# A change to a kernel

A Trainium2 kernel in raw Bass. Each change is traced through the code before it is run; then its result is given, and at the end why.

## The inputs

The reference program's inputs, by name, type and shape:

~~~text
x: float32 [8, 100, 512]
ctx_1024: float32 [8, 722, 512]
L0_xattn_Wq: float32 [512, 512]
L0_xattn_bq: float32 [512]
L0_xattn_Wk: float32 [512, 512]
L0_xattn_bk: float32 [512]
L0_xattn_Wv: float32 [512, 512]
L0_xattn_bv: float32 [512]
L0_xattn_Wo: float32 [512, 512]
L0_xattn_bo: float32 [512]
L0_ffn_theta: float32 [512, 512]
L0_ffn_phi: float32 [512, 512]
L0_ffn_theta_noise: float32 [512, 512]
L0_ffn_phi_noise: float32 [512, 512]
~~~

## The kernel

This version passes the check below.

~~~python
from contextlib import ExitStack
import concourse.bass as bass
from concourse import mybir
F32 = mybir.dt.float32
BF16 = mybir.dt.bfloat16
I32 = mybir.dt.int32
ALU = mybir.AluOpType
ACT = mybir.ActivationFunctionType
AX = mybir.AxisListType.X
P = 128
TWO_PI = 6.283185307179586
TWO_PI_HI = 6.28125
TWO_PI_LO = TWO_PI - TWO_PI_HI
ROUND = 1.5 * 2.0 ** 23
PI_BELOW = 3.1415925
LN_EPS = 1e-5
SUM_TOL = 1e-5
TOP = 40
PIECES = 12
NEWTON_MAX = 28
LOWEST = -3.0e38
class Ring:
    def __init__(self, per_pass):
        self.n, self.per_pass, self.passes = 0, per_pass, 0
    def take(self):
        n = self.n
        self.n += 1
        return n % 2, n, n + self.passes * self.per_pass if self.per_pass else n
def build_kernel(nc, x, ctx_in, Wq, bq, Wk, bk, Wv, bv, Wo, bo, theta, phi, theta_noise, phi_noise, out):
    B, L, D = x.shape
    N = ctx_in.shape[1]
    H = 16
    DH = D // H
    DC = D // P
    G = H // DC
    NC = -(-N // P)
    LAST = N - (NC - 1) * P
    HALF = N // 2
    TH = NC // 2 * L
    SCALE = float(DH) ** -0.5
    NCAND = 8 * PIECES
    cuts = [N * i // PIECES for i in range(PIECES + 1)]
    USES = H + 1 + NC // 2 + 1 + 1 + NC // 2 + 1 + DC
    assert D == DC * P and H == DC * G and N == 2 * HALF and NC % 2 == 0 and USES % 2 == 0
    es = ExitStack()
    with es:
        def sb(name, shape, dt=F32):
            return es.enter_context(nc.sbuf_tensor(name, shape, dt))
        def sem(name):
            return es.enter_context(nc.semaphore(name))
        wq, wk, wv, wo = (sb(n, [P, DC, D]) for n in ("wq", "wk", "wv", "wo"))
        wcos, wsin = sb("wcos", [P, DC, D]), sb("wsin", [P, DC, D])
        ctx_nat = sb("ctx_nat", [P, NC, D])
        ctxT = sb("ctxT", [P, DC, NC * P])
        kT = sb("kT", [P, DC, N])
        v = sb("v", [P, NC, D])
        S = sb("S", [P, H, NC * P])
        pT = sb("pT", [P, G, NC * L])
        qz = sb("qz", [P, DC, G, L])
        q_raw = sb("q_raw", [P, DC, L])
        aT = sb("aT", [P, DC, L])
        xT, x2T = sb("xT", [P, DC, L]), sb("x2T", [P, DC, L])
        ident = sb("ident", [P, P])
        ones = sb("ones", [P, 1])
        bk_c, bq_c, bv_c = sb("bk_c", [P, DC]), sb("bq_c", [P, DC]), sb("bv_c", [P, DC])
        bo_b = sb("bo_b", [L, D])
        xq, xr, xn, x1, x2n, att = (sb(n, [L, D]) for n in ("xq", "xr", "xn", "x1", "x2n", "att"))
        sq = sb("sq", [L, 2, D])
        cand = sb("cand", [L, G, NCAND])
        top = sb("top", [L, G, TOP])
        topz, csum, gk = (sb(n, [L, G, TOP]) for n in ("topz", "csum", "gk"))
        chain0, inv_k = sb("chain0", [L, G, TOP]), sb("inv_k", [L, G, TOP])
        g_max = sb("g_max", [L, G])
        neg_tau = sb("neg_tau", [L, H])
        row_sum = sb("row_sum", [L, H])
        flag = sb("flag", [L, G])
        flag_i = sb("flag_i", [1, G], I32)
        again = sb("again", [P, 32])
        againT = sb("againT", [P, 32])
        again_m = sb("again_m", [P, 1])
        again_i = sb("again_i", [P, 1], I32)
        count, inv_count, total, delta = (sb(n, [L, 1]) for n in ("count", "inv_count", "total", "delta"))
        eps_t = sb("eps_t", [L, 1])
        eps_c = eps_t[:, :]
        scratch = sb("scratch", [L, N], BF16)
        st1, mv1, sd1 = sb("st1", [L, 6]), sb("mv1", [L, 2]), sb("sd1", [L, 2])
        st2, mv2, sd2 = sb("st2", [L, 6]), sb("mv2", [L, 2]), sb("sd2", [L, 2])
        work = es.enter_context(nc.psum_tensor("work", [P, 2, 2, 512], F32))
        tps = es.enter_context(nc.psum_tensor("tps", [P, 2, 512], F32))
        mix_bank = es.enter_context(nc.psum_tensor("mix_bank", [P, 512], F32))
        flag_bank = es.enter_context(nc.psum_tensor("flag_bank", [P, 512], F32))
        mix_ps, flag_ps = mix_bank[:, 0:L], flag_bank[0:1, 0:G]
        in_ctx, in_xq, in_xr = sem("in_ctx"), sem("in_xq"), sem("in_xr")
        in_wk, in_wq, in_wv, in_wo = sem("in_wk"), sem("in_wq"), sem("in_wv"), sem("in_wo")
        in_bias, in_angle = sem("in_bias"), sem("in_angle")
        stored, store_seen = sem("stored"), sem("store_seen")
        pad_zero, ident0, const_ready, bq_scaled = (sem("pad_zero"), sem("ident0"), sem("const_ready"), sem("bq_scaled"))
        dve_const, angle_step = sem("dve_const"), sem("angle_step")
        angle_ready, ffn_w = sem("angle_ready"), sem("ffn_w")
        work_full = sem("work_full")
        xT_ready, q_raw_ready, qz_ready = (sem(n) for n in ("xT_ready", "q_raw_ready", "qz_ready"))
        ctxT_ready, k_ready, v_ready = sem("ctxT_ready"), sem("k_ready"), sem("v_ready")
        s_ready, tau_ready, relu_done = sem("s_ready"), sem("tau_ready"), sem("relu_done")
        flag_ready, flag_sum, verified = sem("flag_ready"), sem("flag_sum"), sem("verified")
        pT_full, pT_ready, mix_full, mix_read = (sem(n) for n in ("pT_full", "pT_ready", "mix_full", "mix_read"))
        att_ready, x1_ready, res_ready = (sem(n) for n in ("att_ready", "x1_ready", "res_ready"))
        find, tau_step, check_step, fix = sem("find"), sem("tau_step"), sem("check_step"), sem("fix")
        scores_seen = sem("scores_seen")
        ln1_stat, ln1_sd, ln1_step, xn_ready = (sem(n) for n in ("ln1_stat", "ln1_sd", "ln1_step", "xn_ready"))
        ln2_stat, ln2_sd, ln2_step, x2n_ready = (sem(n) for n in ("ln2_stat", "ln2_sd", "ln2_step", "x2n_ready"))
        x2T_ready, sq_ready, sqsum_ready, root_ready, y_ready = (
            sem(n) for n in ("x2T_ready", "sq_ready", "sqsum_ready", "root_ready", "y_ready"))
        block = es.enter_context(nc.Block())
        def passes(eng, one_pass, ring=None):
            one_pass(0, True, False)
            if ring:
                ring.passes = 0
                start = ring.n
            with eng.Fori(1, B - 1) as b:
                if ring:
                    ring.passes = b - 1
                one_pass(b, False, False)
            if ring:
                ring.passes = 0
                assert ring.n - start == ring.per_pass
                ring.n = start + (B - 2) * ring.per_pass
            one_pass(B - 1, False, True)
        @block.sync
        def _(sp):
            def load_ctx(b):
                sp.wait_ge(ctxT_ready, NC // 2 * b)
                src = ctx_in[bass.ds(b, 1), :, :]
                sp.dma_start(ctx_nat[:, 0:NC - 1, :],
                             src[:, 0:(NC - 1) * P, :].rearrange("a (c p) d -> p (a c) d", p=P)).then_inc(in_ctx, 16)
                sp.dma_start(ctx_nat[0:LAST, NC - 1, :],
                             src[:, (NC - 1) * P:N, :].rearrange("a p d -> p (a d)")).then_inc(in_ctx, 16)
            def load_x(buf, b, done):
                sp.dma_start(buf[:, :], x[bass.ds(b, 1), :, :].rearrange("a l d -> l (a d)")).then_inc(done, 16)
            def weight(dst, src, done):
                sp.dma_start(dst, src.rearrange("(c p) n -> p c n", p=P)).then_inc(done, 16)
            load_x(xq, 0, in_xq)
            sp.wait_ge(pad_zero, 1)
            load_ctx(0)
            for dst, src in ((bq_c, bq), (bk_c, bk), (bv_c, bv)):
                sp.dma_start(dst[:, :], src.rearrange("(m p) -> p m", p=P),
                             allow_slow_non_contiguous=True).then_inc(in_bias, 16)
            sp.dma_start(bo_b[:, :], bo.rearrange("(a n) -> a n", a=1).broadcast_to([L, D])).then_inc(in_bias, 16)
            weight(wq[:, :, :], Wq, in_wq)
            weight(wk[:, :, :], Wk, in_wk)
            weight(wcos[:, :, :], theta, in_angle)
            weight(v[:, 0:DC, :], theta_noise, in_angle)
            weight(wsin[:, :, :], phi, in_angle)
            weight(wo[:, :, :], Wo, in_wo)
            weight(wv[:, :, :], Wv, in_wv)
            sp.wait_ge(angle_step, 1)
            weight(v[:, 0:DC, :], phi_noise, in_angle)
            def one_pass(b, first, last):
                if not last:
                    sp.wait_ge(xn_ready, b + 1)
                    load_x(xq, b + 1, in_xq)
                if first:
                    load_x(xr, 0, in_xr)
                else:
                    sp.wait_ge(x1_ready, b)
                    load_x(xr, b, in_xr)
                if not last:
                    load_ctx(b + 1)
                if not first:
                    store(b - 1)
                    sp.wait_ge(stored, 16 * b)
                    sp.sem_inc(store_seen, 1)
            def store(b):
                sp.wait_ge(y_ready, b + 1)
                sp.dma_start(out[bass.ds(b, 1), :, :].rearrange("a l d -> l (a d)"), att[:, :]).then_inc(stored, 16)
            passes(sp, one_pass)
            store(B - 1)
            sp.wait_ge(stored, 16 * B)
        @block.gpsimd
        def _(pool):
            pool.memset(ctx_nat[64:P, NC - 1, :], 0.0).then_inc(pad_zero, 1)
            pool.wait_ge(pad_zero, 1)
            pool.memset(S[:, :, N:NC * P], 0.0).then_inc(pad_zero, 1)
            pool.wait_ge(pad_zero, 2)
            pool.memset(ident[:, :], 0.0).then_inc(ident0, 1)
            pool.wait_ge(ident0, 1)
            pool.affine_select(out=ident[:, :], in_=ident[:, :], compare_op=ALU.not_equal, fill=1.0,
                               base=0, pattern=[[-1, P]], channel_multiplier=1).then_inc(const_ready, 1)
            pool.wait_ge(const_ready, 1)
            pool.memset(ones[:, :], 1.0).then_inc(const_ready, 1)
            pool.wait_ge(const_ready, 2)
            pool.memset(qz[:, :, :, :], 0.0).then_inc(const_ready, 1)
            pool.wait_ge(const_ready, 3)
            pool.wait_ge(in_bias, 64)
            pool.tensor_scalar(bq_c[:, :], bq_c[:, :], SCALE, None, ALU.mult).then_inc(bq_scaled, 1)
            pool.wait_ge(bq_scaled, 1)
            def pad_q(b):
                pool.wait_ge(q_raw_ready, b + 1)
                for j in range(G):
                    r = slice(DH * j, DH * (j + 1))
                    pool.tensor_tensor(qz[r, :, j, :], q_raw[r, :, :],
                                       bq_c[r, :].rearrange("p (m a) -> p m a", a=1).broadcast_to([DH, DC, L]),
                                       ALU.add).then_inc(qz_ready, 1)
                    pool.wait_ge(qz_ready, G * b + j + 1)
            def residual(b):
                pool.wait_ge(in_xr, 16 * (b + 1))
                pool.tensor_tensor(xr[:, :], xr[:, :], bo_b[:, :], ALU.add).then_inc(res_ready, 1)
                pool.wait_ge(res_ready, b + 1)
            pad_q(0)
            def one_pass(b, first, last):
                if not first:
                    pass
                if not last:
                    residual(b)
                    pad_q(b + 1)
                else:
                    residual(b)
            passes(pool, one_pass)
        @block.tensor
        def _(pe):
            ring = Ring(USES)
            def take():
                return work[:, ring.take()[0], :, :]
            def transpose_x(src, psum):
                for c in range(DC):
                    last = nc.tensor.transpose(psum[:, c * L:(c + 1) * L], src[:, c * P:(c + 1) * P], ident[0:L, 0:L])
                return last
            def project(psum, lhs, w):
                for c in range(DC):
                    last = nc.tensor.matmul(psum, lhs(c), w(c), start=(c == 0), stop=(c == DC - 1))
                return last
            def q_of(b):
                pe.wait_ge(xT_ready, b + 1)
                pe.wait_ge(v_ready, NC // 2 * b)
                buf = take()
                for m in range(DC):
                    last = project(buf[:, 0, m * L:(m + 1) * L],
                                   lambda c: wq[:, c, m * P:(m + 1) * P], lambda c: xT[:, c, :])
                last.then_inc(work_full, 1)
            def transpose_ctx(b, x2T_before):
                pe.wait_ge(in_ctx, 32 * (b + 1))
                for i in range(NC // 2):
                    if i == 0:
                        pe.wait_ge(x2T_ready, x2T_before)
                    elif i == 1:
                        pe.wait_ge(q_raw_ready, b + 1)
                    else:
                        pe.wait_ge(ctxT_ready, NC // 2 * b + i - 1)
                    buf = take()
                    for j in range(2):
                        for c in range(DC):
                            last = nc.tensor.transpose(buf[:, j, c * P:(c + 1) * P],
                                                       ctx_nat[:, 2 * i + j, c * P:(c + 1) * P], ident[:, :])
                    last.then_inc(work_full, 1)
            def k_of(b, m, squares_before):
                if m == 0:
                    pe.wait_ge(ctxT_ready, NC // 2 * (b + 1))
                elif m == 1:
                    pe.wait_ge(sq_ready, squares_before)
                else:
                    pe.wait_ge(k_ready, DC * b + m - 1)
                buf = take()
                for half in range(2):
                    last = project(buf[:, half, 0:HALF], lambda c: wk[:, c, m * P:(m + 1) * P],
                                   lambda c: ctxT[:, c, half * HALF:(half + 1) * HALF])
                last.then_inc(work_full, 1)
            def v_of(b, i, first, last_pass):
                if i == 0:
                    pe.wait_ge(s_ready, H * (b + 1))
                elif i == 1:
                    if not first:
                        pe.wait_ge(att_ready, b)
                    if not last_pass:
                        pe.wait_ge(xT_ready, b + 2)
                else:
                    pe.wait_ge(v_ready, NC // 2 * b + i - 1)
                buf = take()
                for j in range(2):
                    kc = 2 * i + j
                    last = project(buf[:, j, :], lambda c: ctxT[:, c, kc * P:(kc + 1) * P], lambda c: wv[:, c, :])
                last.then_inc(work_full, 1)
            def scores(b, h):
                if h == 0:
                    pe.wait_ge(k_ready, DC * (b + 1))
                elif h >= 2:
                    pe.wait_ge(s_ready, H * b + h - 1)
                buf = take()
                for half in range(2):
                    last = nc.tensor.matmul(buf[0:L, half, 0:HALF], qz[:, h // G, h % G, :],
                                            kT[:, h // G, half * HALF:(half + 1) * HALF], start=True, stop=True)
                last.then_inc(work_full, 1)
            def transpose_p(b, g):
                pe.wait_ge(verified, DC * b + g + 1)
                for i in range(2 * G):
                    h, half = G * g + i // 2, i % 2
                    if i >= 2:
                        pe.wait_ge(pT_ready, 2 * H * b + 2 * G * g + i - 1)
                    for c in range(NC // 2):
                        kc = half * NC // 2 + c
                        last = nc.tensor.transpose(tps[:, half, c * L:(c + 1) * L],
                                                   S[0:L, h, kc * P:(kc + 1) * P], ident[0:L, 0:L])
                    last.then_inc(pT_full, 1)
            def mix(b, g):
                pe.wait_ge(pT_ready, 2 * (H * b + G * (g + 1)))
                if g == 0:
                    pe.wait_ge(v_ready, NC // 2 * (b + 1))
                else:
                    pe.wait_ge(mix_read, DC * b + g)
                for kc in range(NC):
                    for j in range(G):
                        h = G * g + j
                        last = nc.tensor.matmul(mix_ps[DH * j:DH * (j + 1), :], v[:, kc, DH * h:DH * (h + 1)],
                                                pT[:, j, kc * L:(kc + 1) * L],
                                                start=(kc == 0), stop=(kc == NC - 1))
                last.then_inc(mix_full, 1)
            def sum_flags(b, g):
                pe.wait_ge(flag_ready, DC * b + g + 1)
                nc.tensor.matmul(flag_ps, ones[0:L, :], flag[:, :], start=True, stop=True).then_inc(flag_sum, 1)
            def o_of(b, buf):
                pe.wait_ge(mix_read, DC * (b + 1))
                return project(buf[0:L, 0, :], lambda c: aT[:, c, :], lambda c: wo[:, c, :])
            def xT_of(b, buf):
                pe.wait_ge(xn_ready, b + 1)
                return transpose_x(xn, buf[:, 1, :])
            def x2T_of(b, sem_before, value):
                pe.wait_ge(sem_before, value)
                pe.wait_ge(x2n_ready, b + 1)
                transpose_x(x2n, take()[:, 0, :]).then_inc(work_full, 1)
            def ffn_of(b, sem_before, value):
                pe.wait_ge(sem_before, value)
                pe.wait_ge(x2T_ready, b + 1)
                buf = take()
                project(buf[0:L, 0, :], lambda c: x2T[:, c, :], lambda c: wcos[:, c, :])
                project(buf[0:L, 1, :], lambda c: x2T[:, c, :], lambda c: wsin[:, c, :]).then_inc(work_full, 1)
            pe.wait_ge(const_ready, 3)
            xT_of(0, take()).then_inc(work_full, 1)
            pe.wait_ge(in_wq, 16)
            q_of(0)
            transpose_ctx(0, 0)
            pe.wait_ge(in_wk, 16)
            for m in range(DC):
                k_of(0, m, 0)
            pe.wait_ge(in_wo, 16)
            pe.wait_ge(in_wv, 16)
            def one_pass(b, first, last):
                pe.wait_ge(qz_ready, G * (b + 1))
                for g in range(DC):
                    if not first:
                        transpose_p(b - 1, g)
                        if g == 0:
                            sum_flags(b - 1, DC - 1)
                        mix(b - 1, g)
                    for j in range(G):
                        scores(b, G * g + j)
                pe.wait_ge(s_ready, H * (b + 1) - 1)
                buf = take()
                if not first:
                    end = o_of(b - 1, buf)
                if not last:
                    end = xT_of(b + 1, buf)
                end.then_inc(work_full, 1)
                for i in range(NC // 2):
                    v_of(b, i, first, last)
                sum_flags(b, 0)
                if not first:
                    x2T_of(b - 1, v_ready, NC // 2 * b + 2)
                if not last:
                    q_of(b + 1)
                sum_flags(b, 1)
                if not last:
                    transpose_ctx(b + 1, 0 if first else b)
                if not first:
                    pe.wait_ge(ffn_w, 2)
                    if last:
                        ffn_of(b - 1, v_ready, NC // 2 * (b + 1))
                    else:
                        ffn_of(b - 1, ctxT_ready, NC // 2 * (b + 1) + 2)
                if not last:
                    k_of(b + 1, 0, 0)
                    k_of(b + 1, 1, 0 if first else b)
                sum_flags(b, 2)
                if not last:
                    k_of(b + 1, 2, 0)
                    k_of(b + 1, 3, 0)
            passes(pe, one_pass, ring)
            b = B - 1
            for g in range(DC):
                transpose_p(b, g)
                if g == 0:
                    sum_flags(b, DC - 1)
                mix(b, g)
            pe.wait_ge(x2T_ready, b)
            o_of(b, take()).then_inc(work_full, 1)
            x2T_of(b, sq_ready, b)
            ffn_of(b, att_ready, b + 1)
        @block.scalar
        def _(act):
            ring = Ring(USES)
            def empty():
                slot, n, count_now = ring.take()
                act.wait_ge(work_full, count_now + 1)
                return work[:, slot, :, :]
            def copy(dst, src, **kw):
                return nc.scalar.activation(dst, src, ACT.Copy, **kw)
            def q_of(b):
                copy(q_raw[:, :, :], empty()[:, 0, 0:DC * L].rearrange("p (m l) -> p m l", m=DC),
                     scale=SCALE).then_inc(q_raw_ready, 1)
            def ctxT_of(b, i):
                dst = ctxT[:, :, 2 * i * P:2 * (i + 1) * P].rearrange("p c (j k) -> p j c k", j=2)
                src = empty()
                for j in range(2):
                    last = copy(dst[:, j, :, :], src[:, j, :].rearrange("p (c k) -> p c k", c=DC))
                last.then_inc(ctxT_ready, 1)
            def k_of(b, m):
                nc.scalar.activation(kT[:, m, :].rearrange("p (a n) -> p a n", a=2), empty()[:, :, 0:HALF],
                                     ACT.Identity, bias=bk_c[:, m:m + 1]).then_inc(k_ready, 1)
            def v_of(b, i):
                copy(v[:, 2 * i:2 * i + 2, :], empty()[:, :, :]).then_inc(v_ready, 1)
            def s_of(b, h):
                copy(S[0:L, h, 0:N].rearrange("p (a n) -> p a n", a=2),
                     empty()[0:L, :, 0:HALF]).then_inc(s_ready, 1)
            def relu(b, h):
                if h % G == 0:
                    act.wait_ge(tau_ready, DC * b + h // G + 1)
                nc.scalar.activation(S[0:L, h, 0:N], S[0:L, h, 0:N], ACT.Relu, bias=neg_tau[:, h:h + 1],
                                     accum_out=row_sum[:, h:h + 1]).then_inc(relu_done, 1)
            def pT_of(b, g):
                if g > 0:
                    act.wait_ge(mix_full, DC * b + g)
                for i in range(2 * G):
                    act.wait_ge(pT_full, 2 * H * b + 2 * G * g + i + 1)
                    copy(pT[:, i // 2, i % 2 * TH:(i % 2 + 1) * TH], tps[:, i % 2, 0:TH]).then_inc(pT_ready, 1)
            def mix_of(b, g):
                act.wait_ge(mix_full, DC * b + g + 1)
                nc.scalar.activation(aT[:, g, :], mix_ps, ACT.Identity, bias=bv_c[:, g:g + 1]).then_inc(mix_read, 1)
            def ln_sd(b, mv, sd, stat, done):
                act.wait_ge(stat, b + 1)
                nc.scalar.activation(sd[:, 0:1], mv[:, 1:2], ACT.Sqrt, bias=eps_c).then_inc(done, 1)
            def squares(b):
                nc.scalar.activation(sq[:, :, :], empty()[0:L, :, :], ACT.Square).then_inc(sq_ready, 1)
            def root(b):
                act.wait_ge(sqsum_ready, b + 1)
                nc.scalar.activation(sq[:, 0, :], sq[:, 1, :], ACT.Sqrt).then_inc(root_ready, 1)
            def x2T_of(b):
                copy(x2T[:, :, :], empty()[:, 0, 0:DC * L].rearrange("p (m l) -> p m l", m=DC))\
                    .then_inc(x2T_ready, 1)
            def sines(i, buf):
                act.wait_ge(angle_ready, i + 1)
                nc.scalar.activation(buf[:, :, :], buf[:, :, :], ACT.Sin).then_inc(ffn_w, 1)
            act.wait_ge(dve_const, 3)
            ln_sd(0, mv1, sd1, ln1_stat, ln1_sd)
            copy(xT[:, :, :], empty()[:, 1, 0:DC * L].rearrange("p (m l) -> p m l", m=DC))\
                .then_inc(xT_ready, 1)
            q_of(0)
            for i in range(NC // 2):
                ctxT_of(0, i)
            act.wait_ge(in_bias, 64)
            for m in range(DC):
                k_of(0, m)
            def one_pass(b, first, last):
                for g in range(DC):
                    if not first:
                        pT_of(b - 1, g)
                        mix_of(b - 1, g)
                    for j in range(G):
                        s_of(b, G * g + j)
                        if g == DC - 1:
                            relu(b, j)
                    if g == 1 and not last:
                        ln_sd(b + 1, mv1, sd1, ln1_stat, ln1_sd)
                src = empty()
                if not first:
                    if last:
                        act.wait_ge(stored, 16 * (b - 1))
                    copy(att[:, :], src[0:L, 0, :]).then_inc(att_ready, 1)
                if not last:
                    copy(xT[:, :, :], src[:, 1, 0:DC * L].rearrange("p (m l) -> p m l", m=DC)).then_inc(xT_ready, 1)
                relu(b, G)
                if first:
                    act.wait_ge(angle_step, 9)
                v_of(b, 0)
                relu(b, G + 1)
                v_of(b, 1)
                if first:
                    sines(0, wcos)
                    sines(1, wsin)
                else:
                    ln_sd(b - 1, mv2, sd2, ln2_stat, ln2_sd)
                relu(b, G + 2)
                v_of(b, 2)
                relu(b, G + 3)
                if not first:
                    x2T_of(b - 1)
                relu(b, 2 * G)
                if not last:
                    q_of(b + 1)
                relu(b, 2 * G + 1)
                if not last:
                    ctxT_of(b + 1, 0)
                relu(b, 2 * G + 2)
                if not last:
                    ctxT_of(b + 1, 1)
                relu(b, 2 * G + 3)
                if not last:
                    ctxT_of(b + 1, 2)
                if not first:
                    squares(b - 1)
                for m in range(DC):
                    if not last:
                        k_of(b + 1, m)
                    relu(b, 3 * G + m)
                    if m == 1 and not first:
                        root(b - 1)
            passes(act, one_pass, ring)
            b = B - 1
            for g in range(DC):
                pT_of(b, g)
                mix_of(b, g)
            act.wait_ge(stored, 16 * (B - 1))
            copy(att[:, :], empty()[0:L, 0, :]).then_inc(att_ready, 1)
            ln_sd(b, mv2, sd2, ln2_stat, ln2_sd)
            x2T_of(b)
            squares(b)
            root(b)
        @block.vector
        def _(dve):
            FIND = G + G * (2 * TOP // 8 - 1)
            def layer_norm(b, src, in_wait, stats, mv, sd, dst, stat, sd_done, step, done):
                dve.sem_clear(step)
                in_wait()
                nc.vector.bn_stats(stats[:, :], src[:, :]).then_inc(step, 1)
                dve.wait_ge(step, 1)
                nc.vector.bn_aggr(mv[:, :], stats[:, :]).then_inc(stat, 1)
                dve.wait_ge(sd_done, b + 1)
                nc.vector.reciprocal(sd[:, 1:2], sd[:, 0:1]).then_inc(step, 1)
                dve.wait_ge(step, 2)
                nc.vector.tensor_scalar(dst[:, :], src[:, :], mv[:, 0:1], sd[:, 1:2],
                                        ALU.subtract, ALU.mult).then_inc(done, 1)
            def ln1(b):
                layer_norm(b, xq, lambda: dve.wait_ge(in_xq, 16 * (b + 1)), st1, mv1, sd1, xn,
                           ln1_stat, ln1_sd, ln1_step, xn_ready)
            def thresholds(b, g):
                base = step = 0
                dve.wait_ge(s_ready, H * b + G * (g + 1))
                dve.sem_inc(scores_seen, 1)
                dve.sem_clear(find)
                dve.sem_clear(tau_step)
                for j in range(G):
                    h = G * g + j
                    for i in range(PIECES):
                        last = nc.vector.max(cand[:, j, 8 * i:8 * i + 8], S[0:L, h, cuts[i]:cuts[i + 1]])
                    last.then_inc(find, 1)
                n = G
                for r in range(TOP // 8):
                    for j in range(G):
                        dve.wait_ge(find, base + n - G + j + 1)
                        nc.vector.max(top[:, j, 8 * r:8 * r + 8], cand[:, j, :]).then_inc(find, 1)
                    n += G
                    if r < TOP // 8 - 1:
                        for j in range(G):
                            dve.wait_ge(find, base + n - G + j + 1)
                            nc.vector.match_replace(cand[:, j, :], top[:, j, 8 * r:8 * r + 8], cand[:, j, :],
                                                    LOWEST).then_inc(find, 1)
                        n += G
                assert n == FIND
                dve.wait_ge(find, base + FIND)
                nc.vector.tensor_tensor(topz[:, :, :], top[:, :, :], top[:, :, 0:1].broadcast_to([L, G, TOP]),
                                        ALU.subtract).then_inc(tau_step, 1)
                dve.wait_ge(tau_step, step + 1)
                flat = lambda t: t[:, :, :].rearrange("p g k -> p (g k)")
                nc.vector.tensor_tensor_scan(flat(csum), flat(chain0), flat(topz), 0.0,
                                             ALU.mult, ALU.add).then_inc(tau_step, 1)
                dve.wait_ge(tau_step, step + 2)
                nc.vector.scalar_tensor_tensor(flat(gk), flat(csum), -1.0, flat(inv_k),
                                               ALU.add, ALU.mult).then_inc(tau_step, 1)
                dve.wait_ge(tau_step, step + 3)
                nc.vector.reduce_max(g_max[:, :], gk[:, :, :], AX).then_inc(tau_step, 1)
                dve.wait_ge(tau_step, step + 4)
                nc.vector.scalar_tensor_tensor(neg_tau[:, G * g:G * (g + 1)], g_max[:, :], -1.0, top[:, :, 0],
                                               ALU.mult, ALU.subtract).then_inc(tau_ready, 1)
            def newton(h, n):
                p = S[0:L, h, 0:N]
                nc.vector.tensor_scalar(scratch[:, :], p, 0.0, None, ALU.is_gt, ALU.add,
                                        accum_out=count[:, :]).then_inc(fix, 1)
                dve.wait_ge(fix, n + 1)
                nc.vector.tensor_scalar(scratch[:, :], p, 1.0, None, ALU.mult, ALU.add,
                                        accum_out=total[:, :]).then_inc(fix, 1)
                nc.vector.reciprocal(inv_count[:, :], count[:, :]).then_inc(fix, 1)
                dve.wait_ge(fix, n + 3)
                nc.vector.scalar_tensor_tensor(delta[:, :], total[:, :], -1.0, inv_count[:, :],
                                               ALU.add, ALU.mult).then_inc(fix, 1)
                dve.wait_ge(fix, n + 4)
                nc.vector.tensor_scalar(delta[:, :], delta[:, :], 0.0, None, ALU.max).then_inc(fix, 1)
                dve.wait_ge(fix, n + 5)
                nc.vector.tensor_scalar(p, p, delta[:, :], 0.0, ALU.subtract, ALU.max).then_inc(fix, 1)
                dve.wait_ge(fix, n + 6)
                return n + 6
            def refine(h):
                dve.sem_clear(fix)
                n = newton(h, 0)
                n = newton(h, n)
                nc.vector.tensor_scalar(scratch[:, :], S[0:L, h, 0:N], 1.0, None, ALU.mult, ALU.add,
                                        accum_out=total[:, :]).then_inc(fix, 1)
                dve.wait_ge(fix, n + 1)
                nc.vector.tensor_scalar(again[0:L, 0:1], total[:, :], 1.0 + SUM_TOL, None, ALU.is_gt).then_inc(fix, 1)
                dve.wait_ge(fix, n + 2)
                nc.vector.transpose(againT[:, :], again[:, :]).then_inc(fix, 1)
                dve.wait_ge(fix, n + 3)
                nc.vector.reduce_max(again_m[:, :], againT[:, :], AX).then_inc(fix, 1)
                dve.wait_ge(fix, n + 4)
                nc.vector.tensor_copy(again_i[:, :], again_m[:, :]).then_inc(fix, 1)
                dve.wait_ge(fix, n + 5)
                left = [dve.value_load(again_i[32 * q:32 * q + 1, 0:1], min_val=0, max_val=1) for q in range(P // 32)]
                with dve.If(left[0] + left[1] + left[2] + left[3] > 0):
                    with dve.Fori(0, NEWTON_MAX) as _:
                        dve.sem_clear(fix)
                        newton(h, 0)
            def mark(b, g):
                dve.wait_ge(relu_done, H * b + G * (g + 1))
                nc.vector.tensor_scalar(flag[:, :], row_sum[:, G * g:G * (g + 1)], 1.0 + SUM_TOL, None,
                                        ALU.is_gt).then_inc(flag_ready, 1)
            def settle(b, g):
                dve.sem_clear(check_step)
                dve.wait_ge(flag_sum, DC * b + g + 1)
                nc.vector.tensor_copy(flag_i[:, :], flag_ps).then_inc(check_step, 1)
                dve.wait_ge(check_step, 1)
                for j in range(G):
                    rows_left = dve.value_load(flag_i[0:1, j:j + 1], min_val=0, max_val=L)
                    with dve.If(rows_left > 0):
                        refine(G * g + j)
                dve.sem_inc(verified, 1)
            def check(b, g):
                mark(b, g)
                settle(b, g)
            def tail1(b):
                def x1_of():
                    dve.wait_ge(att_ready, b + 1)
                    dve.wait_ge(res_ready, b + 1)
                    nc.vector.tensor_tensor(x1[:, :], att[:, :], xr[:, :], ALU.add).then_inc(x1_ready, 1)
                    dve.wait_ge(x1_ready, b + 1)
                layer_norm(b, x1, x1_of, st2, mv2, sd2, x2n, ln2_stat, ln2_sd, ln2_step, x2n_ready)
            def tail2(b):
                dve.wait_ge(sq_ready, b + 1)
                nc.vector.tensor_tensor(sq[:, 1, :], sq[:, 0, :], sq[:, 1, :], ALU.add).then_inc(sqsum_ready, 1)
                dve.wait_ge(root_ready, b + 1)
                nc.vector.tensor_tensor(att[:, :], x1[:, :], sq[:, 0, :], ALU.add).then_inc(y_ready, 1)
            def angles(i, w, shift):
                n = [4 * i]
                turns = pT[:, :, :].rearrange("p g n -> p (g n)")[:, 0:DC * D].rearrange("p (c n) -> p c n", c=DC)
                def link(ins):
                    ins.then_inc(angle_step, 1)
                    n[0] += 1
                    dve.wait_ge(angle_step, n[0])
                n[0] = 8 * i
                link(nc.vector.tensor_tensor(w[:, :, :], w[:, :, :], v[:, 0:DC, :], ALU.add))
                link(nc.vector.tensor_scalar(turns, w[:, :, :], shift, 1.0 / TWO_PI, ALU.add, ALU.mult))
                link(nc.vector.tensor_scalar(turns, turns, ROUND, None, ALU.add))
                link(nc.vector.tensor_scalar(turns, turns, ROUND, None, ALU.subtract))
                link(nc.vector.scalar_tensor_tensor(w[:, :, :], turns, -TWO_PI_HI, w[:, :, :], ALU.mult, ALU.add))
                link(nc.vector.scalar_tensor_tensor(w[:, :, :], turns, -TWO_PI_LO, w[:, :, :], ALU.mult, ALU.add))
                link(nc.vector.tensor_scalar(w[:, :, :], w[:, :, :], shift, PI_BELOW, ALU.add, ALU.min))
                link(nc.vector.tensor_scalar(w[:, :, :], w[:, :, :], -PI_BELOW, None, ALU.max))
                dve.sem_inc(angle_ready, 1)
            nc.vector.memset(chain0[:, :, 1:TOP], 1.0)
            nc.vector.memset(chain0[:, :, 0:1], 0.0)
            nc.vector.memset(again[:, :], 0.0)
            for k in range(TOP):
                last = nc.vector.memset(inv_k[:, :, k:k + 1], 1.0 / (k + 1))
            last.then_inc(dve_const, 1)
            nc.vector.memset(eps_c, LN_EPS).then_inc(dve_const, 2)
            dve.wait_ge(dve_const, 3)
            ln1(0)
            dve.wait_ge(in_angle, 48)
            angles(0, wcos, TWO_PI / 4)
            dve.wait_ge(in_angle, 64)
            angles(1, wsin, 0.0)
            def one_pass(b, first, last):
                if not first:
                    check(b - 1, DC - 1)
                thresholds(b, 0)
                if not last:
                    ln1(b + 1)
                thresholds(b, 1)
                check(b, 0)
                thresholds(b, 2)
                if not first:
                    tail1(b - 1)
                check(b, 1)
                thresholds(b, 3)
                check(b, 2)
                if not first:
                    tail2(b - 1)
            passes(dve, one_pass)
            check(B - 1, DC - 1)
            tail1(B - 1)
            tail2(B - 1)
_INS = ["x", "ctx_1024", "L0_xattn_Wq", "L0_xattn_bq", "L0_xattn_Wk", "L0_xattn_bk", "L0_xattn_Wv", "L0_xattn_bv",
        "L0_xattn_Wo", "L0_xattn_bo", "L0_ffn_theta", "L0_ffn_phi", "L0_ffn_theta_noise", "L0_ffn_phi_noise"]
def kernel(**inputs):
    import numpy as np
    import concourse.bacc as bacc
    from concourse.bass_utils import run_bass_kernel_spmd
    nc = bacc.Bacc("TRN2", target_bir_lowering=False, num_devices=1)
    arrays, args = {}, []
    for name in _INS:
        a = np.ascontiguousarray(inputs[name])
        arrays[f"in_{name}"] = a
        args.append(nc.dram_tensor(f"in_{name}", a.shape, mybir.dt.from_np(a.dtype), kind="ExternalInput").ap())
    args.append(nc.dram_tensor("out_y", inputs["x"].shape, F32, kind="ExternalOutput").ap())
    build_kernel(nc, *args)
    r = run_bass_kernel_spmd(nc, [arrays], core_ids=[0])
    return r.results[0]["out_y"]
~~~

## The check

Each version is built for the chip and then run in the instruction-level simulator with its race detector on. The run must end, and the outputs must be finite and agree with the reference within bounds. A version can fail by a data race, a semaphore race, a deadlock, NaN or inf, wrong values, a read of memory that it has not written, or a refusal by the build. The simulator fills memory that was never written with NaN and refuses most reads of bytes that still belong to an earlier tile.

## Change 1, to the kernel above

~~~diff
--- before.py
+++ after.py
@@ -73,8 +73,8 @@
         g_max = sb("g_max", [L, G])
         neg_tau = sb("neg_tau", [L, H])
         row_sum = sb("row_sum", [L, H])
-        flag = sb("flag", [L, G])
-        flag_i = sb("flag_i", [1, G], I32)
+        flag = sb("flag", [L, G + 1])
+        flag_i = sb("flag_i", [1, G + 1], I32)
         again = sb("again", [P, 32])
         againT = sb("againT", [P, 32])
         again_m = sb("again_m", [P, 1])
@@ -89,7 +89,7 @@
         tps = es.enter_context(nc.psum_tensor("tps", [P, 2, 512], F32))
         mix_bank = es.enter_context(nc.psum_tensor("mix_bank", [P, 512], F32))
         flag_bank = es.enter_context(nc.psum_tensor("flag_bank", [P, 512], F32))
-        mix_ps, flag_ps = mix_bank[:, 0:L], flag_bank[0:1, 0:G]
+        mix_ps, flag_ps = mix_bank[:, 0:L], flag_bank[0:1, 0:G + 1]
         in_ctx, in_xq, in_xr = sem("in_ctx"), sem("in_xq"), sem("in_xr")
         in_wk, in_wq, in_wv, in_wo = sem("in_wk"), sem("in_wq"), sem("in_wv"), sem("in_wo")
         in_bias, in_angle = sem("in_bias"), sem("in_angle")
@@ -288,12 +288,13 @@
                     last = nc.tensor.matmul(buf[0:L, half, 0:HALF], qz[:, h // G, h % G, :],
                                             kT[:, h // G, half * HALF:(half + 1) * HALF], start=True, stop=True)
                 last.then_inc(work_full, 1)
-            def transpose_p(b, g):
-                pe.wait_ge(verified, DC * b + g + 1)
-                for i in range(2 * G):
-                    h, half = G * g + i // 2, i % 2
-                    if i >= 2:
-                        pe.wait_ge(pT_ready, 2 * H * b + 2 * G * g + i - 1)
+            def transpose_p(b, g, j):
+                if j == 0:
+                    pe.wait_ge(verified, DC * b + g + 1)
+                h = G * g + j
+                for half in range(2):
+                    if j > 0:
+                        pe.wait_ge(pT_ready, 2 * (H * b + h) + half - 1)
                     for c in range(NC // 2):
                         kc = half * NC // 2 + c
                         last = nc.tensor.transpose(tps[:, half, c * L:(c + 1) * L],
@@ -343,14 +344,18 @@
             pe.wait_ge(in_wv, 16)
             def one_pass(b, first, last):
                 pe.wait_ge(qz_ready, G * (b + 1))
+                if not first:
+                    for j in range(G):
+                        transpose_p(b - 1, 0, j)
                 for g in range(DC):
                     if not first:
-                        transpose_p(b - 1, g)
-                        if g == 0:
-                            sum_flags(b - 1, DC - 1)
                         mix(b - 1, g)
                     for j in range(G):
                         scores(b, G * g + j)
+                        if not first and g < DC - 1:
+                            transpose_p(b - 1, g + 1, j)
+                    if g == 0 and not first:
+                        sum_flags(b - 1, DC - 1)
                 pe.wait_ge(s_ready, H * (b + 1) - 1)
                 buf = take()
                 if not first:
@@ -358,9 +363,10 @@
                 if not last:
                     end = xT_of(b + 1, buf)
                 end.then_inc(work_full, 1)
-                for i in range(NC // 2):
-                    v_of(b, i, first, last)
+                v_of(b, 0, first, last)
                 sum_flags(b, 0)
+                v_of(b, 1, first, last)
+                v_of(b, 2, first, last)
                 if not first:
                     x2T_of(b - 1, v_ready, NC // 2 * b + 2)
                 if not last:
@@ -383,10 +389,10 @@
                     k_of(b + 1, 3, 0)
             passes(pe, one_pass, ring)
             b = B - 1
+            sum_flags(b, DC - 1)
             for g in range(DC):
-                transpose_p(b, g)
-                if g == 0:
-                    sum_flags(b, DC - 1)
+                for j in range(G):
+                    transpose_p(b, g, j)
                 mix(b, g)
             pe.wait_ge(x2T_ready, b)
             o_of(b, take()).then_inc(work_full, 1)
@@ -423,12 +429,12 @@
                     act.wait_ge(tau_ready, DC * b + h // G + 1)
                 nc.scalar.activation(S[0:L, h, 0:N], S[0:L, h, 0:N], ACT.Relu, bias=neg_tau[:, h:h + 1],
                                      accum_out=row_sum[:, h:h + 1]).then_inc(relu_done, 1)
-            def pT_of(b, g):
+            def pT_of(b, g, j):
                 if g > 0:
                     act.wait_ge(mix_full, DC * b + g)
-                for i in range(2 * G):
-                    act.wait_ge(pT_full, 2 * H * b + 2 * G * g + i + 1)
-                    copy(pT[:, i // 2, i % 2 * TH:(i % 2 + 1) * TH], tps[:, i % 2, 0:TH]).then_inc(pT_ready, 1)
+                for half in range(2):
+                    act.wait_ge(pT_full, 2 * (H * b + G * g + j) + half + 1)
+                    copy(pT[:, j, half * TH:(half + 1) * TH], tps[:, half, 0:TH]).then_inc(pT_ready, 1)
             def mix_of(b, g):
                 act.wait_ge(mix_full, DC * b + g + 1)
                 nc.scalar.activation(aT[:, g, :], mix_ps, ACT.Identity, bias=bv_c[:, g:g + 1]).then_inc(mix_read, 1)
@@ -457,12 +463,16 @@
             for m in range(DC):
                 k_of(0, m)
             def one_pass(b, first, last):
+                if not first:
+                    for j in range(G):
+                        pT_of(b - 1, 0, j)
                 for g in range(DC):
                     if not first:
-                        pT_of(b - 1, g)
                         mix_of(b - 1, g)
                     for j in range(G):
                         s_of(b, G * g + j)
+                        if not first and g < DC - 1:
+                            pT_of(b - 1, g + 1, j)
                         if g == DC - 1:
                             relu(b, j)
                     if g == 1 and not last:
@@ -513,7 +523,8 @@
             passes(act, one_pass, ring)
             b = B - 1
             for g in range(DC):
-                pT_of(b, g)
+                for j in range(G):
+                    pT_of(b, g, j)
                 mix_of(b, g)
             act.wait_ge(stored, 16 * (B - 1))
             copy(att[:, :], empty()[0:L, 0, :]).then_inc(att_ready, 1)
@@ -616,21 +627,18 @@
                         newton(h, 0)
             def mark(b, g):
                 dve.wait_ge(relu_done, H * b + G * (g + 1))
-                nc.vector.tensor_scalar(flag[:, :], row_sum[:, G * g:G * (g + 1)], 1.0 + SUM_TOL, None,
-                                        ALU.is_gt).then_inc(flag_ready, 1)
+                nc.vector.tensor_scalar(flag[:, 0:G], row_sum[:, G * g:G * (g + 1)], 1.0 + SUM_TOL, None,
+                                        ALU.is_gt, ALU.add, accum_out=flag[:, G:G + 1]).then_inc(flag_ready, 1)
             def settle(b, g):
                 dve.sem_clear(check_step)
                 dve.wait_ge(flag_sum, DC * b + g + 1)
                 nc.vector.tensor_copy(flag_i[:, :], flag_ps).then_inc(check_step, 1)
                 dve.wait_ge(check_step, 1)
-                for j in range(G):
-                    rows_left = dve.value_load(flag_i[0:1, j:j + 1], min_val=0, max_val=L)
-                    with dve.If(rows_left > 0):
-                        refine(G * g + j)
+                with dve.If(dve.value_load(flag_i[0:1, G:G + 1], min_val=0, max_val=G * L) > 0):
+                    for j in range(G):
+                        with dve.If(dve.value_load(flag_i[0:1, j:j + 1], min_val=0, max_val=L) > 0):
+                            refine(G * g + j)
                 dve.sem_inc(verified, 1)
-            def check(b, g):
-                mark(b, g)
-                settle(b, g)
             def tail1(b):
                 def x1_of():
                     dve.wait_ge(att_ready, b + 1)
@@ -675,22 +683,28 @@
             angles(1, wsin, 0.0)
             def one_pass(b, first, last):
                 if not first:
-                    check(b - 1, DC - 1)
+                    mark(b - 1, 3)
                 thresholds(b, 0)
+                if not first:
+                    settle(b - 1, 3)
                 if not last:
                     ln1(b + 1)
                 thresholds(b, 1)
-                check(b, 0)
+                mark(b, 0)
                 thresholds(b, 2)
+                settle(b, 0)
                 if not first:
                     tail1(b - 1)
-                check(b, 1)
+                mark(b, 1)
                 thresholds(b, 3)
-                check(b, 2)
+                settle(b, 1)
+                mark(b, 2)
                 if not first:
                     tail2(b - 1)
+                settle(b, 2)
             passes(dve, one_pass)
-            check(B - 1, DC - 1)
+            mark(B - 1, 3)
+            settle(B - 1, 3)
             tail1(B - 1)
             tail2(B - 1)
 _INS = ["x", "ctx_1024", "L0_xattn_Wq", "L0_xattn_bq", "L0_xattn_Wk", "L0_xattn_bk", "L0_xattn_Wv", "L0_xattn_bv",
~~~

### Trace

1. Hunks in order.
- `flag` becomes [L,5], `flag_i` [1,5], `flag_ps` = `flag_bank[0:1, 0:5]` (G=4, DC=4, H=16).
- PE `transpose_p` takes one head `j`; it touches `verified`, `pT_ready`, `tps`, `S`.
- PE `one_pass`: group 0's transposes come first, group g+1's are interleaved with scores of group g, and `sum_flags(b-1, 3)` moves to the end of g=0.
- `sum_flags(b,0)` moves between `v_of(b,0)` and `v_of(b,1)`. In the epilogue `sum_flags(b,3)` comes first.
- ACT `pT_of` takes one head and is interleaved likewise, also in the epilogue.
- DVE `mark` adds an `accum_out`; `settle` gains an outer `If`; `check` is removed; marks and settles are spread around `thresholds`, `tail1` and `tail2`.

2. Flag shapes and operands. `mark` writes `flag[:, 0:G]` and accumulates into `flag[:, G:G + 1]`, so all five columns are written before `sum_flags` reads `flag[:, :]`. The matmul is [L,1] by [L,5] into 5 fp32 of one bank; `tensor_copy` moves [1,5] from PSUM to int32 in SBUF. The form `..., None, ALU.is_gt, ALU.add, accum_out=` is the one `newton` uses for `count`. All operands are fp32 and the two outputs are disjoint columns. Does the total keep its meaning? Column G is the count over four heads, at most G*L, which is the `max_val`. Column G is zero exactly when all four head columns are zero, so the outer `If` skips nothing needed. The growth is a few bytes.

3. Is the single `flag` overwritten early? The DVE order in a middle pass is mark(b-1,3), thresholds 0, settle(b-1,3), ln1, thresholds 1, mark 0, thresholds 2, settle 0, tail1, mark 1, thresholds 3, settle 1, mark 2, tail2, settle 2. One mark is outstanding at a time, and each settle waits `flag_sum >= DC*b+g+1`, so the matmul has read `flag` before the next mark. `flag_ps` is rewritten only after PE sees the next `flag_ready`, issued after the previous settle's `dve.wait_ge(check_step, 1)`. No PE write meets a DVE read of that bank. `check_step` is cleared only after its own wait has passed.

4. `tps` and counts. The old wait was 2Hb+2Gg+i-1 with i=2j+half; the new one is `2 * (H * b + h) + half - 1` with h=4g+j, the same number. For batch 0, g=1, j=1, half=0 it is 9: copies 0..8 are done, and copy 8 was the last reader of half 0. At j=0 there is no such wait. Can group 1's first transpose overwrite group 0's last slice? Before it, PE passes `mix(b-1, 0)`, which waits `pT_ready >= 2*(H*b'+4)`, all eight copies. The same holds at g=1 and g=2. Across batches, the last mix waited for all copies of group 3. The `pT_full` counts match on ACT: 2*(Hb+4g+j)+half+1.

5. `pT` is single. ACT's `pT_of(b-1, g+1, j)` writes it during g, while mix g may be reading. It first waits `mix_full >= DC*b'+g+1`, which that mix raises; ACT has already passed the same count in `mix_of(b-1, g)`. For group 0 of a new batch, ACT has passed the previous batch's `mix_of(...,3)`. Closed.

6. Does `s_of(b, h)` overwrite an `S` head before its b-1 transpose? Head 0 at g=0 follows the prologue's `pT_of(b-1,0,0..3)` on ACT, each waiting for `pT_full`. Head 4 at g=1 is transposed in g=0 with j=0, and head 12 at g=3 in g=2. ACT waited for each `pT_full` before the overwrite.
The riskiest new overlap is thresholds(b,0) before settle(b-1,3): settle may refine heads 12..15 of b-1 while ACT writes heads of b. `transpose_p(b-1,3,0)` waits `verified >= 4b`, raised after that refine, and `s_of(b,12)` comes only after it. Thresholds 0 reads heads 0..3, disjoint from 12..15, and waits `s_ready >= 16b+4`.

7. Is there a cycle at the start of a pass? PE g=0 needs verified 4(b-1)+1 and +2, given in pass b-1, then `sum_flags(b-1,3)` needs mark(b-1,3), which needs `relu_done >= 16b`, finished by ACT at the end of pass b-1. Thresholds 0 needs scores 0..3, which precede that sum on PE, and their copies on ACT, interleaved in the same order. Then settle(b-1,3) proceeds; PE asks for verified 4b only in g=2. Group 2 in g=1 asks for 4b-1, settle(b-1,2), already reached by DVE.
ACT's `ln_sd(b + 1, ...)` at the end of g=1 needs ln1 after settle(b-1,3), whose matmul is at the end of PE's g=0. No return edge from g=2.

8. Interleaving itself: PE goes scores(4g+j), transposes(g+1,j); ACT goes `s_of(4g+j)`, `pT_of(g+1,j)`. Scores(5) wait for s_ready 16b+4; transposes j=1 wait for copies of j=0, which on ACT need only scores 4g already issued. At g=3 no transposes remain, and the relus need tau of thresholds 0. The work ring's take order is unchanged since `tps` and `flag_ps` are outside it.

9. Middle of the pass. `sum_flags(b,0)` before `v_of(b,1)` needs mark 0: relus 0..3, run in ACT's g=3 ahead of any V copy, and thresholds 1. The latter needs ln1, whose ACT part is at g=1. On ACT, `v_of(b,1)` can wait safely. `ln_sd(b-1, mv2...)` waits for tail1, after settle 0, whose matmul precedes `v_of(b,1)` on PE; tail1 also needs `att_ready`, already given.
Mark 1 needs relus 4..7; relu 7 precedes `x2T_of` on ACT and follows the third V copy, which PE issues without mark 1. Tail1 has run, so x2T and q proceed, then `sum_flags(b,1)`.

10. Late part. Thresholds 3 precedes settle 1, so relu 12 has its tau. Mark 2 needs relu 11, after ctxT 1; PE issues those transposes after `sum_flags(b,1)`, which needs only mark 1. Tail2 now stands between mark 2 and settle 2: it waits for squares and for `root`, which ACT reaches after k 0, k 1 and relus 12, 13. PE issues k 0 and k 1 before `sum_flags(b,2)`. PE's k 2 needs mark 2 only, not settle 2. No cycle.

11. First and last passes. First: no mark(b-1,3), thresholds 0, ln1(1), then the same chain; `angle_step` 9 is raised before DVE's passes. Last: no ln1, k or q; ffn waits for all V copies and x2T; squares come before relu 12 and root after relu 13. Epilogue: mark(B-1,3), PE's sum first, settle, then transposes for group 3. Groups 0..2 are already verified. No increment is lost: DC `flag_sum` and `verified` per batch, in g order.

12. DVE neighbours. Does a read follow an unwaited write on DVE? The Trainium skill says the drain does not protect that case. `settle` reads `flag_ps` after `flag_sum`, and loads `flag_i` after `check_step`. Nested loads re-read `flag_i`, which nothing changes during refine. `thresholds` between mark and settle shares no buffer with either: cand, top and neg_tau against flag, flag_i and scratch. `neg_tau` for group 0 was last read by relus of b-1, covered by the `relu_done` wait.

13. Forecast: no fault found. The riskiest new overlap is thresholds(b,0) and new scores before settle(b-1,3), closed by `verified >= 4b` ahead of group 3's transposes. The remaining doubt is the deeper nested `If` with its added register load, whose limits are not printed. The version should pass.

Verdict before the run: it passes the check (chance of passing: 88 in 100).

### Result

The version passed the check.

## Why change 1 passed

A near version deadlocked:

~~~text
DeadlockException: Deadlock detected!
simulate(): machine quiescent with 18 timeline(s) still parked — deadlock:
  Core 0: DVE waits for ACT, ACT waits for DVE.
  The program has branches, so an instruction said to be still to come may never run.
  Core 0: DVE is stuck at I-5813 (TensorScalarPtr, kernel.py:630): relu_done (Sem128) is 22 and must be >= 24. ACT I-2062 (Activation, kernel.py:430) adds 1 on each pass of its loop, and ACT is st
~~~

From that version to this one:

~~~diff
--- before.py
+++ after.py
@@ -694,7 +694,7 @@
                 thresholds(b, 2)
                 settle(b, 0)
+                if not first:
+                    tail1(b - 1)
                 mark(b, 1)
-                if not first:
-                    tail1(b - 1)
                 thresholds(b, 3)
                 settle(b, 1)
~~~

The easiest place to break is where `mark(b, 1)`, split off from `check(b, 1)`, stands relative to `tail1(b - 1)`. `mark(b, 1)` waits `dve.wait_ge(relu_done, H * b + G * (g + 1))`, 16b+8, so it needs relus 0 to 7 of the pass. On ACT, from the second pass on, relus 6 and 7 stand behind `ln_sd(b - 1, mv2, sd2, ln2_stat, ln2_sd)`, which waits for `ln2_stat`, raised by `tail1`'s `bn_aggr`. The line that keeps it right is `tail1(b - 1)` standing before `mark(b, 1)` in DVE's order. `tail1` waits for `att_ready`, `res_ready` and, in its `layer_norm`, ACT's `ln2_sd`; all three come without mark 1.

The near version put `mark(b, 1)` first. Its message, "relu_done (Sem128) is 22 and must be >= 24", fits b=1: 16 plus relus 0 to 5 is 22, and 16+8 is 24. DVE waits for ACT. ACT's part of the message is cut off, but the message says that ACT waits for DVE, and between relus 5 and 6 the only ACT wait on a DVE semaphore is in that `ln_sd`. The rule comes from the code: both queues wait in program order, and each stood before what the other needed.

In the kernel before the change, `tail1(b - 1)` likewise preceded `check(b, 1)`. The later split also holds: relus 8 to 11, needed by `mark(b, 2)`, precede `squares` and `root` on ACT. The simulator pass shows nothing about the chip.

The trace in hindsight. The forecast was right. Step 9 decided it: `ln_sd` "waits for tail1, after settle 0", and mark 1 comes after tail1. It did not say that relus 6 and 7 stand behind that `ln_sd`, which is the edge the near version closed into a cycle; step 13 named another overlap as riskiest.

Step 12 is false in "shares no buffer with either": `thresholds` reads `S`, and `settle` may read and write `S` through `refine`. The heads are disjoint: 0..3 against 12..15, 8..11 against 0..3, and 12..15 against 4..7. Step 1 is false in "interleaved likewise, also in the epilogue": there `pT_of` takes one head at a time, but the heads of a group are copied in a row with no score copies between them.

The pass settles step 13's doubt about the nested `If` and its register load for the build and simulator. No step rested on left-out lines.

To carry over. When a combined check is split into a mark and a settle, look at what the mark's wait needs on the other engine: here, a mark that needs a `relu` standing behind an `ln_sd` must be issued after the `ln1` or `tail1` that feeds that `ln_sd`.
